# A change to a kernel

A Trainium2 kernel in raw Bass. Each change is traced through the code before it is run; then its result is given, and at the end why.

## The inputs

From the reference program:

~~~python
kernel_name = 'mk_gnn_resnorm_d2_gnn_r8_7e9587'
~~~

The reference program's inputs, by name, type and shape:

~~~text
x: float32 [12500, 96]
src: int32 [212500]
dst: int32 [212500]
edge_attr_96: float32 [212500, 96]
L0_gnn_W: float32 [96, 96]
L0_gnn_b: float32 [96]
L1_gnn_Wq: float32 [96, 96]
L1_gnn_bq: float32 [96]
L1_gnn_Wk: float32 [96, 96]
L1_gnn_bk: float32 [96]
L1_gnn_We: float32 [96, 96]
L1_gnn_be: float32 [96]
L1_gnn_Wv: float32 [96, 96]
L1_gnn_bv: float32 [96]
~~~

## The kernel

This version passes the check below. Parts that the changes do not touch are left out, as marked.

~~~python
from contextlib import ExitStack
import concourse.bass as bass
from concourse import mybir
from concourse.alu_op_type import AluOpType as ALU
FP32 = mybir.dt.float32
I32 = mybir.dt.int32
ACT = mybir.ActivationFunctionType
AX = mybir.AxisListType
DVE_ENGINE = mybir.EngineType.DVE
PE_ENGINE = mybir.EngineType.PE
POOL_ENGINE = mybir.EngineType.Pool
ACT_ENGINE = mybir.EngineType.Activation
SP_ENGINE = mybir.EngineType.SP
P = 128
NODES, EDGES, D, HEADS = 12500, 212500, 96, 8
HD = D // HEADS
NT = -(-NODES // P)
# ... lines 18 to 21 left out
PLAIN = 44
E0 = PLAIN * G * P
RUN = -(-(EDGES - E0) // P)
PADR = RUN * P - (EDGES - E0)
BLK = 11
CAP = BLK * P
# ... lines 28 to 34 stand in the diff
FULL = -(-NT // CT) - 1
NC = FULL + min(2, NT - FULL * CT)
PER = -(-(CN * EDGES) // (NODES * G * P))
# ... lines 38 to 41 left out
SLOTS = RINGC * CT
W0 = 2 * D
# ... lines 44 to 46 left out
RE = 4
# ... lines 48 to 53 left out
KV = D + W1
# ... lines 55 to 59 left out
def first_tile(c):
    return c * CT if c <= FULL else NT - 1
# ... lines 62 to 67 left out
WIDE = {"turn": 1, "copy": 2, "out": 3, "stats": 4, "root": 4, "norm": 6, "turn_x1": 7, "copy_x1": 7, "project": 8,
        "evict": 8, "turn1": 2, "quot1": 2, "stats1": 3, "norm1": 5, "root1": 5}
NEAR = {"turn": 0, "copy": 0, "out": 1, "stats": 2, "root": 1, "norm": 3, "turn_x1": 3, "copy_x1": 2, "project": 3,
        "evict": 3, "turn1": 1, "quot1": 1, "stats1": 2, "norm1": 3, "root1": 3}
def last0(c):
    if c == NC - 1:
        return NG0 - 1
    edge = (min(CN * (c + 1), (NT - 1) * P) * EDGES) // NODES
    at = edge // (G * P)
    if edge > E0:
# ... lines 78 to 87 stand in the diff
    return last_group(c) + (WIDE if c < FULL - 1 else NEAR)[name]
def build(nc, x, src_pt, dst_pt, first, run_src_in, run_dst_in, run_first_in, ids, edge_t, w0, wqkv, we, out):
    ctx = ExitStack()
    with ctx:
        def sb(name, shape, dt=FP32):
            return ctx.enter_context(nc.sbuf_tensor(name, shape, dt))
        def ps(name, shape, dt=FP32):
            return ctx.enter_context(nc.psum_tensor(name, shape, dt))
        def sem(name):
            return ctx.enter_context(nc.semaphore(name))
# ... lines 98 to 102 left out
        x1 = sb("x1", [P, NT, D])
        sums0 = sb("sums0", [P, SLOTS * W0])
        sums1 = sb("sums1", [W1, SW])
        rows = sb("rows", [P, R1, G, KV])
        src_i = sb("src_i", [P, NG * G], I32)
        rel = sb("rel", [P, NG, G])
        lane = sb("lane", [P, NG0, G])
        src_c = sb("src_c", [P, NC0 * G], I32)
        own = sb("own", [P, CT, W0])
# ... lines 112 to 118 stand in the diff
        worst = sb("worst", [P, 1])
        top2 = sb("top2", [1, 1])
        flag2 = sb("flag2", [1, 1], I32)
        base = sb("base", [P, NG], I32)
        slot = sb("slot", [1, NG], I32)
        halves = sb("halves", [1, NG0, 2], I32)
# ... lines 125 to 130 left out
        late = sb("late", [P, RE * 2 * D + 2 * G * D + 2 * G * W1 + 2 * CT * D])
        score = sb("score", [P, 2, G, HEADS])
        merged = sb("merged", [P, CT, D])
        mt = sb("mt", [D + 1, CN])
        x1t = sb("x1t", [D + 1, CN])
        qkv = sb("qkv", [P, 2, CT, D + KV])
        ys = sb("ys", [P, CT, D])
# ... lines 138 to 145 left out
        ident = sb("ident", [P, P])
        zeros = sb("zeros", [P, 3 * D])
        ones = sb("ones", [1, P])
        w0_sb = sb("w0_sb", [D + 1, D])
        wqkv_sb = sb("wqkv_sb", [D + 1, D + KV])
        we_sb = sb("we_sb", [D + 1, D])
        xmax = sb("xmax", [P, XP])
        both = sb("both", [P, 2])
# ... lines 154 to 162 left out
        vals = late[:, ends[2]:ends[3]].rearrange("p (a b c) -> p a b c", b=G, c=W1)
        outs = late[:, ends[3]:ends[4]].rearrange("p (a b c) -> p a b c", b=CT, c=D)
        spread = qkv[:, :, :, :].rearrange("p a b c -> p (a b c)")
        beside = rows[:, :, :, :].rearrange("p a b c -> p (a b c)")[:, R0 * G * D:R0 * G * D + RUN]
        run_dst = late[:, RUN:2 * RUN + 1].bitcast(I32)
        packed = late[:, 0:RUN].bitcast(I32)
# ... lines 169 to 179 stand in the diff
        base_f = spread[0:1, RUN + 64 + NG0:RUN + 64 + NG0 + NC0]
        ahead0 = ahead[0:1, 0:NG0]
        xr = rows[:, :, :, :].rearrange("p a b c -> p (a b c)")[:, 0:R0 * G * D].rearrange(
            "p (a b c) -> p a b c", b=G, c=D)
        dst_i = qkv[:, :, :, :].rearrange("p a b c -> p (a b c)")[:, 0:NG * G].bitcast(I32)
        line = qkv[0:1, :, :, :].rearrange("p a b c -> p (a b c)")
        e_ids = line[:, 0:2 * P].bitcast(I32)
        e_state, e_row, e_diff, e_query, e_proj, e_prod = (
            line[:, lo:hi] for lo, hi in ((3 * D, 6 * D), (6 * D, 6 * D + KV), (9 * D, 11 * D), (11 * D, 12 * D),
# ... lines 189 to 191 left out
        banks = ps("banks", [P, 8, 512])
        ps_sum0 = [banks[:, b, 0:W0] for b in range(2)]
# ... lines 194 to 205 stand in the diff
        ps_q = [banks[:, 2 + b, 0:G * D] for b in range(2)]
        ps_t = banks[:, 4, 0:2 * P]
        ps_sum1 = [banks[0:W1, 5 + b, 0:WIN] for b in range(2)]
        ps_iota = [banks[:, 5 + b, WIN:2 * WIN] for b in range(2)]
        ps_exp = [banks[:, 5 + b, 2 * WIN:2 * WIN + G * HEADS].rearrange("p (a b) -> p a b", b=HEADS)
# ... lines 211 to 226 left out
        s_runs = sem("s_runs")
        s_packed = sem("s_packed")
        s_turned = sem("s_turned")
        s_list = sem("s_list")
# ... lines 231 to 245 left out
        s_add = sem("s_add")
# ... lines 247 to 252 left out
        s_mt = sem("s_mt")
        s_yx = sem("s_yx")
# ... lines 255 to 260 left out
        s_norm = sem("s_norm")
        s_xtr = sem("s_xtr")
        s_x1t = sem("s_x1t")
        s_qkv = sem("s_qkv")
        s_ev = sem("s_ev")
        s_kvw = [sem(f"s_kvw{b}") for b in range(2)]
        s_qrw = [sem(f"s_qrw{b}") for b in range(2)]
        s_pad = sem("s_pad")
        s_row1 = [sem(f"s_row1_{r}") for r in range(R1)]
        s_ea = [sem(f"s_ea{r}") for r in range(RE)]
# ... lines 271 to 334 left out
        def ring(c):
            return (first_tile(c) % SLOTS) * P
        def slots(c, n):
            lo = (first_tile(c) % SLOTS) * W0
            return sums0[:, lo:lo + n * W0].rearrange("p (k c) -> p k c", c=W0)
        block = ctx.enter_context(nc.Block())
        @block.sync
        def _(sp):
            def store_tables(c):
                b, n = c % 2, tiles_of_chunk(c)
                sp.wait_ge(s_ev, first_tile(c) + n)
# ... lines 346 to 351 stand in the diff
                b, n = c % 2, tiles_of_chunk(c)
                sp.wait_ge(s_y2, c + 1)
                sp.dma_start(out[:, first_tile(c):first_tile(c) + n, :], outs[:, b, 0:n, :]).then_inc(s_out[b], 16)
            def tables_written():
                for b in range(2):
                    sp.wait_ge(s_kvw[b], 16 * ((NC + 1 - b) // 2))
                    sp.wait_ge(s_qrw[b], 16 * ((NC + 1 - b) // 2))
            sp.dma_start(src_i[:, 0:R0 * G], src_pt[:, 0:R0 * G]).then_inc(s_src[0], 16)
            sp.dma_start(dst_i[:, :], dst_pt).then_inc(s_dst, 16)
            sp.dma_start(base[:, :], first.to_broadcast([P, NG])).then_inc(s_dst, 16)
# ... lines 362 to 365 left out
            sp.dma_start(w0_sb[:, :], w0).then_inc(s_w, 16)
            sp.dma_start(wqkv_sb[:, 0:2 * D], wqkv[:, 0:2 * D]).then_inc(s_w, 16)
# ... lines 368 to 370 left out
            sp.dma_start(run_dst[:, :], run_dst_in).then_inc(s_runs, 16)
            sp.dma_start(packed[:, :], run_src_in).then_inc(s_runs, 16)
            sp.dma_start(run_first[:, :], run_first_in.to_broadcast([P, P])).then_inc(s_runs, 16)
            sp.wait_ge(s_init, 1)
            sp.dma_start(query[NT * P:NT * P + P, :], zeros[:, 0:D]).then_inc(s_pad, 16)
            def edge_by_edge(gathers, s_edge, s_loaded, s_done, s_stored, state, new_state, before_tile=None):
                with sp.Fori(0, NG) as g:
                    for k in range(G):
# ... lines 379 to 384 left out
                        with sp.Fori(0, P) as u:
# ... lines 386 to 389 left out
                            for to, table, which in gathers:
                                sp.dma_start(to, table[bass.ds(rows_of[which], 1), :]).then_inc(s_loaded, 16)
# ... lines 392 to 431 left out
            with sp.If(unequal(sp, SP_ENGINE)):
                flat0 = state0.rearrange("(k p) c -> p k c", p=P)
                flat1 = state1.rearrange("(k p) c -> p k c", p=P)
                sp.dma_start(flat0, zeros[:, :].unsqueeze(1).to_broadcast([P, NT, 3 * D])).then_inc(s_prep, 16)
                sp.dma_start(flat1, zeros[:, 0:W1].unsqueeze(1).to_broadcast([P, NT, W1])).then_inc(s_prep, 16)
# ... lines 437 to 439 left out
                for c in range(NC):
                    lo, n, at = first_tile(c) * P, tiles_of_chunk(c), first_tile(c) // CT
# ... lines 442 to 447 left out
                def project(g, k):
# ... lines 449 to 458 left out
                for c in range(NC):
                    lo, n, at = first_tile(c) * P, tiles_of_chunk(c) * P, first_tile(c) // CT
                    if at >= RINGC:
                        sp.wait_ge(s_zero1, at - RINGC + 2)
                    with nc.allow_non_contiguous_dma(reason="the ordered path turns its rows over"):
                        sp.dma_start(sums1[:, ring(c):ring(c) + n],
                                     state1[lo:lo + n, :].rearrange("n c -> c n")).then_inc(s_back1, 16)
                    store_out(c)
                sp.nop(nofuse=True)
            for b in range(2):
                sp.wait_ge(s_out[b], 16 * ((NC + 1 - b) // 2))
        @block.gpsimd
        def _(pool):
            pool.iota(iota_i[:, :], pattern=[[1, P]], base=0, channel_multiplier=0).then_inc(s_const, 1)
            pool.memset(ident[:, :], 1.0).then_inc(s_const, 1)
# ... lines 474 to 504 left out
            with pool.If(1 - unequal(pool, POOL_ENGINE)):
                pool.wait_ge(s_list, 1)
# ... lines 507 to 509 left out
                for b in range(2):
                    pool.wait_ge(s_kvw[b], 16 * ((NC + 1 - b) // 2))
# ... lines 512 to 524 left out
        def _(pe):
            pe.wait_ge(s_const, 4)
            pe.wait_ge(s_both, 2)
            for j in range(2):
                last = nc.tensor.transpose(ps_misc[0:1, j * P:(j + 1) * P], both[:, j:j + 1], ident[:, :])
            last.then_inc(s_flat, 1)
            pe.wait_ge(s_top, 1)
            pe.wait_ge(s_init, 1)
            nc.tensor.matmul(ps_misc[:, 2 * P:2 * P + 1], ones[:, :], top1[:, 2:3], start=True,
# ... lines 534 to 550 stand in the diff
                if c:
                    pe.wait_ge(s_x1t, c)
                for u in range(tiles_of_chunk(c)):
                    last = nc.tensor.transpose(ps_xt[:, u * P:(u + 1) * P], x1[:, first_tile(c) + u, :], ident[:, :])
                last.then_inc(s_xtr, 1)
            def project_nodes(c):
                pe.wait_ge(s_x1t, c + 1)
                for u in range(tiles_of_chunk(c)):
# ... lines 559 to 566 stand in the diff
                    pe.wait_ge(s_fold1, c // RINGC)
                if c:
                    pe.wait_ge(s_quot, c)
                for u in range(tiles_of_chunk(c)):
                    lo = ring(c) + u * P
                    last = nc.tensor.transpose(ps_z[:, u, :], sums1[:, lo:lo + P], ident[0:W1, 0:W1])
# ... lines 573 to 579 left out
                last.then_inc(s_sum, 1)
            with pe.If(1 - irregular(pe, PE_ENGINE)):
# ... lines 582 to 589 stand in the diff
                    nc.tensor.matmul(ps_base, ones[:, :], base_f, start=True, stop=True).then_inc(s_based, 1)
                def turn_worst():
                    pe.wait_ge(s_worst, 1)
# ... lines 593 to 599 stand in the diff
                    if g == 39:
                        turn_worst()
                pe.nop(nofuse=True)
            with pe.If(1 - unequal(pe, PE_ENGINE)):
                def node_stages(at):
                    for c in range(NC):
# ... lines 606 to 613 left out
                for g in range(PLAIN, NG0):
                    sum_rows(g)
                    node_stages(g - 1)
                for at in range(NG0 - 1, NG0 + 9):
                    node_stages(at)
# ... lines 619 to 625 stand in the diff
                    for u in range(tiles_of_group(g)):
                        last = nc.tensor.matmul(ps_e[b][:, u * D:(u + 1) * D], ea[:, r, u, :], we_sb[:, :],
# ... lines 628 to 687 left out
        def _(act):
            def copy_merged(c):
                n = tiles_of_chunk(c) * P
# ... lines 691 to 697 stand in the diff
                if c:
                    act.wait_ge(s_norm, c)
                nc.scalar.activation(std[:, 0:n], inv[:, 0:n], ACT.Sqrt).then_inc(s_std, 1)
            def copy_turned(c):
                n = tiles_of_chunk(c) * P
                act.wait_ge(s_xtr, c + 1)
                if c:
                    act.wait_ge(s_qkv, first_tile(c))
                nc.scalar.copy(x1t[0:D, 0:n], ps_xt[:, 0:n]).then_inc(s_x1t, 1)
            def copy_projected(c, n):
                if c >= 2:
                    act.wait_ge(s_kvw[c % 2], 16 * (c // 2))
# ... lines 710 to 717 stand in the diff
                nc.scalar.activation(std[:, 0:n], inv[:, 0:n], ACT.Sqrt).then_inc(s_std1, 1)
            act.wait_ge(s_init, 1)
# ... lines 720 to 737 left out
            with act.If(1 - unequal(act, ACT_ENGINE)):
                def own_terms(c):
# ... lines 740 to 742 left out
                    nc.scalar.activation(own[:, 0:n, D:W0], x1[:, first_tile(c):first_tile(c) + n, :],
                                         ACT.Relu).then_inc(s_ownr, 1)
                    act.wait_ge(s_ownr, c + 1)
                    nc.scalar.activation(own[:, 0:n, 0:D], own[:, 0:n, D:W0], ACT.Exp,
# ... lines 747 to 753 stand in the diff
                        if stage0(c, "root") == at:
                            root(c)
                        if stage0(c, "copy_x1") == at:
                            copy_turned(c)
                        if stage0(c, "evict") == at:
# ... lines 759 to 765 left out
                def copy_onehot(g):
                    act.wait_ge(s_tr1, g + 1)
                    nc.scalar.copy(onehot_t[:, g % 2, :, :].rearrange("p a b -> p (a b)"), ps_t).then_inc(s_oht, 1)
# ... lines 769 to 785 left out
            with act.If(unequal(act, ACT_ENGINE)):
# ... lines 787 to 794 left out
                with act.Fori(0, NG * G) as t:
                    act.wait_ge(s_proj, t + 1)
                    nc.scalar.copy(prod[:, 0, 0, :], ps_e[0][:, 0:D]).then_inc(s_pcp, 1)
# ... lines 798 to 804 left out
        def _(dve):
            chain = [0]
            def link(ins):
                chain[0] += 1
                ins.then_inc(s_dve, 1)
                dve.wait_ge(s_dve, chain[0])
# ... lines 811 to 824 left out
            V.memset(every[:, :, D:W0], 0.0).then_inc(s_zero, 1)
# ... lines 826 to 838 left out
            late = shift + last_group(FULL) + 1
# ... lines 840 to 858 left out
            V.tensor_reduce(both[:, 1:2], lim[:, :], AX.X, ALU.max).then_inc(s_both, 1)
            def make_onehot0(g):
                n = G
                V.tensor_tensor(onehot[:, g % RO, 0:n, :], ps_lane[(g + 1) % 2].unsqueeze(1).to_broadcast([P, n, P]),
                                lane[:, g, 0:n].unsqueeze(2).to_broadcast([P, n, P]), ALU.is_equal).then_inc(s_oh, 1)
            def make_onehot1(g):
                n = tiles_of_group(g)
                V.tensor_tensor(onehot1[:, g % RO, 0:n, :], ps_iota[g % 2].unsqueeze(1).to_broadcast([P, n, WIN]),
                                rel[:, g, 0:n].unsqueeze(2).to_broadcast([P, n, WIN]), ALU.is_equal).then_inc(s_oh1, 1)
# ... lines 868 to 871 left out
            V.tensor_reduce(both[:, 0:1], xmax[:, :], AX.X, ALU.max).then_inc(s_both, 1)
            dve.wait_ge(s_flat, 1)
            link(V.tensor_reduce(top1[:, 0:2], ps_misc[0:1, 0:2 * P].rearrange("p (a b) -> p a b", b=P), AX.X, ALU.max))
            V.tensor_scalar(top1[:, 2:3], top1[:, 0:1], 0.0, -1.0, ALU.max, ALU.mult).then_inc(s_top, 1)
# ... lines 876 to 879 left out
            def scale_weights():
                dve.wait_ge(s_w, 64)
                V.tensor_scalar(wqkv_sb[:, 0:D], wqkv_sb[:, 0:D], float(HD) ** -0.5, None, ALU.mult).then_inc(s_wi, 1)
            def messages(c):
# ... lines 884 to 892 stand in the diff
                V.tensor_tensor(held, held, weighted, ALU.mult).then_inc(s_ma, 1)
                dve.wait_ge(s_ma, 2 * c + 2)
                V.tensor_tensor(to, held, x1[:, first_tile(c):first_tile(c) + n, :], ALU.add).then_inc(s_msg, 1)
                if first_tile(c) + SLOTS < NT:
                    V.memset(total, TINY)
                    V.memset(weighted, 0.0).then_inc(s_zero, 1)
            def node_stats(c):
                n = tiles_of_chunk(c)
# ... lines 901 to 907 stand in the diff
                last.then_inc(s_bn, 1)
                dve.wait_ge(s_bn, c + 1)
# ... lines 910 to 913 left out
                V.tensor_scalar(inv[:, 0:n], mv[:, 0:n, 1], EPS_LN, None, ALU.add).then_inc(s_ve, 1)
# ... lines 915 to 922 left out
            def quotients(c):
# ... lines 924 to 929 left out
                V.tensor_scalar(zr[:, 0:n, :], z[:, :, :, HD], EPS_Z, None, ALU.add).then_inc(s_zr, 1)
# ... lines 931 to 933 left out
                V.tensor_tensor(ys[:, 0:n, :].rearrange("p k (h d) -> p k h d", d=HD),
                                z[:, :, :, 0:HD],
                                zr[:, 0:n, :].unsqueeze(3).to_broadcast([P, n, HEADS, HD]), ALU.mult).then_inc(s_quot, 1)
                dve.wait_ge(s_quot, c + 1)
                V.tensor_tensor(ys[:, 0:n, :], ys[:, 0:n, :], x1[:, first_tile(c):first_tile(c) + n, :], ALU.add).then_inc(s_res, 1)
            def out_stats(c):
# ... lines 940 to 949 left out
                V.tensor_scalar(inv[:, 0:n], mv[:, 0:n, 1], EPS_LN, None, ALU.add).then_inc(s_ve1, 1)
# ... lines 951 to 960 left out
            def weigh_rows(g):
                b = g % 2
                dve.wait_ge(s_exp, g + 1)
                V.scalar_tensor_tensor(out=ex[:, b, :, D:2 * D], in0=ps_relu[b][:, :, :], scalar=EPS_MSG,
                                       in1=ex[:, b, :, 0:D], op0=ALU.add, op1=ALU.mult).then_inc(s_p, 1)
# ... lines 966 to 970 left out
            def add_rows(g, low, high):
                dve.wait_ge(s_sum, g + 1)
                if g:
                    dve.wait_ge(s_add, g)
                else:
                    dve.wait_ge(s_zero, 1)
                acc = sums0[0:WIN, bass.ds(low, W0)]
                V.tensor_tensor(acc, acc, ps_sum0[g % 2][0:WIN, :], ALU.add)
                acc = sums0[WIN:P, bass.ds(high, W0)]
# ... lines 980 to 1027 stand in the diff
                        lift_movers()
                    if at == 1:
                        leave_others()
                    if at == 2:
                        set_movers(k)
                    if at == 2 and k + 1 < BITS:
                        find_movers(k + 1)
                    if at == 3:
                        lift_movers()
# ... lines 1037 to 1046 stand in the diff
                            last = V.memset(done0[:, last0(c) + 1:hi], CN * (c + 1) if c < FULL else (NT - 1) * P)
# ... lines 1048 to 1075 stand in the diff
                        V.tensor_reduce(bound[0:1, 7:8], ahead0, AX.X, ALU.min)
                        V.tensor_scalar(halves[:, PLAIN:NG0, 1], base0[:, PLAIN:NG0], 7, SLOTS - 1,
                                        ALU.arith_shift_right, ALU.bitwise_and)
                    if g == 35:
                        link(V.tensor_scalar(halves[:, PLAIN:NG0, 0], base0[:, PLAIN:NG0], WIN, None, ALU.add))
# ... lines 1081 to 1090 left out
                    if g == 38:
# ... lines 1092 to 1102 left out
                        V.tensor_reduce(worst[:, :], bound[:, :], AX.X, ALU.max).then_inc(s_worst, 1)
# ... lines 1104 to 1112 left out
                for g in range(PLAIN):
                    weigh_rows(g)
                    if g:
                        if (g - 1) % 2 == 0:
                            ats = slot_values(g - 1)
# ... lines 1118 to 1126 stand in the diff
                ats = slot_values(PLAIN - 2)
                add_rows(PLAIN - 1, ats[2], ats[3])
            with dve.If(irregular(dve, DVE_ENGINE)):
                V.tensor_copy(flag2[:, :], flag[:, :]).then_inc(s_flag2, 1)
            with dve.If(1 - unequal(dve, DVE_ENGINE)):
                def add_own(c, n_added):
                    n = tiles_of_chunk(c)
                    part = own[:, 0:n, 0:D]
                    dve.wait_ge(s_own, c + 1)
                    if c < RINGC:
                        link(V.tensor_tensor(part, part, unlike[:, c * CT:c * CT + n].unsqueeze(2).to_broadcast(
                            [P, n, D]), ALU.mult))
                    link(V.scalar_tensor_tensor(out=own[:, 0:n, D:W0], in0=own[:, 0:n, D:W0], scalar=EPS_MSG,
                                                in1=part, op0=ALU.add, op1=ALU.mult))
                    dve.wait_ge(s_add, n_added)
                    V.tensor_tensor(slots(c, n), slots(c, n), own[:, 0:n, :], ALU.add).then_inc(s_owned, 1)
                    dve.wait_ge(s_owned, c + 1)
                def copy_projected_end():
                    c, u, k = NC - 1, tiles_of_chunk(NC - 1) - 1, NT - 1
                    if c >= 2:
# ... lines 1147 to 1160 stand in the diff
                            node_norm(c)
                for g in range(PLAIN, NG0 + 1):
                    if g < NG0:
                        weigh_rows(g)
                    if g == PLAIN + 1:
# ... lines 1166 to 1178 left out
                def key_products(g):
# ... lines 1180 to 1182 left out
                    V.tensor_tensor(prod[:, b, 0:n, :], rows[:, r, 0:n, 0:D],
                                    ps_q[b][:, 0:n * D].rearrange("p (a b) -> p a b", b=D), ALU.mult).then_inc(s_pk, 1)
                def weigh_values(g):
                    b, r, n = g % 2, g % R1, tiles_of_group(g)
                    dve.wait_ge(s_exp1, g + 1)
                    V.tensor_tensor(vals[:, b, 0:n, :].rearrange("p a (h e) -> p a h e", e=HV),
                                    rows[:, r, 0:n, D:KV].rearrange("p a (h e) -> p a h e", e=HV),
                                    ps_exp[b][:, 0:n, :].unsqueeze(3).to_broadcast([P, n, HEADS, HV]),
                                    ALU.mult).then_inc(s_vals, 1)
                def edge_scores(g):
                    b, n = g % 2, tiles_of_group(g)
                    dve.wait_ge(s_pk, g + 1)
                    V.tensor_tensor(prod[:, b, 0:n, :], prod[:, b, 0:n, :],
                                    ps_e[b][:, 0:n * D].rearrange("p (a b) -> p a b", b=D), ALU.mult).then_inc(s_pe, 1)
                def add_values(g, at):
# ... lines 1198 to 1203 left out
                    V.tensor_tensor(acc, acc, ps_sum1[g % 2], ALU.add).then_inc(s_add1, 1)
                def head_sums(g):
                    b, n = g % 2, tiles_of_group(g)
                    dve.wait_ge(s_pe, g + 1)
                    V.tensor_reduce(score[:, b, 0:n, :], prod[:, b, 0:n, :].rearrange("p a (h d) -> p a h d", d=HD),
                                    AX.X, ALU.add).then_inc(s_red, 1)
# ... lines 1210 to 1218 left out
                def out_stages(at):
                    for c in range(NC):
# ... lines 1221 to 1225 left out
                            out_stats(c)
                        if stage(c, "norm1") == at:
# ... lines 1228 to 1234 stand in the diff
                make_onehot1(0)
                make_onehot1(1)
# ... lines 1237 to 1254 left out
            with dve.If(unequal(dve, DVE_ENGINE)):
# ... lines 1256 to 1258 left out
                with dve.Fori(0, NG * G * P) as n:
                    dve.wait_ge(s_load, n * 32 + 32)
                    V.tensor_scalar(m, m, 0.0, EPS_MSG, ALU.max, ALU.add).then_inc(s_one, 1)
# ... lines 1262 to 1264 left out
                    V.tensor_tensor(e_diff[:, 0:D], top, e_prod, ALU.subtract).then_inc(s_one, 1)
                    V.tensor_tensor(e_diff[:, D:2 * D], m, e_prod, ALU.subtract).then_inc(s_diff, 1)
# ... lines 1267 to 1271 left out
                    V.tensor_tensor(m, m, e_diff[:, D:2 * D], ALU.mult).then_inc(s_one, 1)
                    dve.wait_ge(s_one, n * 5 + 4)
                    V.tensor_tensor(weight, weight, e_diff[:, D:2 * D], ALU.add).then_inc(s_one, 1)
                    V.tensor_tensor(weighted, weighted, m, ALU.add).then_inc(s_new, 1)
# ... lines 1276 to 1284 left out
                dve.wait_ge(s_norm, NC)
                e_score = e_prod[:, 0:HEADS]
                with dve.Fori(0, NG * G * P) as n:
                    dve.wait_ge(s_load1, n * 64 + 64)
                    V.tensor_tensor(e_query, e_query, e_row[:, 0:D], ALU.mult).then_inc(s_one1, 1)
                    dve.wait_ge(s_one1, n * 4 + 1)
                    V.tensor_tensor(e_query, e_query, e_proj, ALU.mult).then_inc(s_one1, 1)
                    dve.wait_ge(s_one1, n * 4 + 2)
                    V.tensor_reduce(e_score, e_query.rearrange("p (h d) -> p h d", d=HD), AX.X, ALU.add).then_inc(s_one1, 1)
# ... lines 1294 to 1296 left out
                    V.tensor_tensor(e_row[:, D:KV].rearrange("p (h e) -> p h e", e=HV),
                                    e_row[:, D:KV].rearrange("p (h e) -> p h e", e=HV),
                                    e_score.unsqueeze(2).to_broadcast([1, HEADS, HV]), ALU.mult).then_inc(s_one1, 1)
                    dve.wait_ge(s_one1, n * 4 + 4)
                    V.tensor_tensor(e_state[:, 0:W1], e_state[:, 0:W1], e_row[:, D:KV], ALU.add).then_inc(s_new1, 1)
# ... lines 1302 to 1308 left out
def kernel(x, src, dst, edge_attr_96, L0_gnn_W, L0_gnn_b, L1_gnn_Wq, L1_gnn_bq, L1_gnn_Wk, L1_gnn_bk,
# ... lines 1310 to 1319 left out
    run_dst = np.concatenate([dst[E0:], spare.astype(dst.dtype)])
    run_dst = np.stack([run_dst[p * RUN:(p + 1) * RUN + 1] for p in range(P)])
# ... lines 1322 to 1347 left out
~~~

## The check

Each version is built for the chip and then run in the instruction-level simulator with its race detector on. The run must end, and the outputs must be finite and agree with the reference within bounds. A version can fail by a data race, a semaphore race, a deadlock, NaN or inf, wrong values, a read of memory that it has not written, or a refusal by the build. The simulator fills memory that was never written with NaN and refuses most reads of bytes that still belong to an earlier tile. The race detector takes semaphore waits and drains, with what follows from them, as order. Queue order serves between TensorE's matmuls and transposes, except in the row-tile case below; on another engine it does not order a compute instruction's write after an earlier compute instruction's read, whatever the distance. It also counts as data races, when nothing orders them, two engines on one PSUM bank and 32-partition quadrant, reads included; two matmuls from different row tiles of one tiling mode into one bank and quadrant; and two Pool instructions in which different Q7 cores both read or both write the same 16 partitions, the cores being counted from each operand's start partition. A wait on an engine's compute instruction covers its earlier compute instructions. Most reads of SBUF or PSUM bytes last written under another tensor's name are refused, padding included.

## Change 1, to the kernel above

~~~diff
--- before.py
+++ after.py
@@ -28,7 +28,8 @@
 NC0 = P * BLK // G
 NG0 = PLAIN + NC0
 BITS = 7
-LOW = 14
+LOW = 15
+HERE = 2 ** (LOW - 1)
 WIN = 64
 CT = 4
 CN = CT * P
@@ -78,10 +79,10 @@
         run, kept = divmod(edge - E0, RUN)
         at = PLAIN + (run * CAP + kept * (EDGES - NODES) // EDGES) // (G * P)
     return max(at + (LAG if c < FULL - 1 else 0), PLAIN + 2 + 8 * c)
-def at0(c):
-    return last0(c) if c < NC - 1 else max(NG0 - 1, last0(FULL) + 3)
+LAST = {"turn": 0, "copy": -1, "out": 0, "stats": 1, "root": 0, "norm": 3, "turn_x1": 3, "copy_x1": 0, "project": 3,
+        "evict": 3}
 def stage0(c, name):
-    return at0(c) + (WIDE if c < FULL - 1 else NEAR)[name]
+    return last0(c) + (WIDE if c < FULL - 1 else NEAR if c < NC - 1 else LAST)[name]
 def wraps(c):
     return 0 < c <= FULL and c % RINGC == 0
 def stage(c, name):
@@ -112,7 +113,6 @@
         node_i = sb("node_i", [P, SLOTS], I32)
         unlike = sb("unlike", [P, SLOTS])
         run_first = sb("run_first", [P, P], I32)
-        run_first_f = sb("run_first_f", [P, P])
         own_first = sb("own_first", [P, 1])
         base0 = sb("base0", [1, NG0], I32)
         bound = sb("bound", [P, 8])
@@ -169,11 +169,8 @@
         packed_f = late[:, 0:RUN]
         step_to = beside
         bit = beside.bitcast(I32)
-        moved = spread[:, 0:RUN + 2 ** (BITS - 1)].bitcast(I32)
-        stays = late[:, RUN:2 * RUN].bitcast(I32)
-        listed = beside[:, 0:CAP].bitcast(I32)
+        moved = spread[:, 0:RUN + 2 ** (BITS - 1)]
         dst_c = late[:, RUN:RUN + CAP].bitcast(I32)
-        lane_c = spread[:, 0:CAP].bitcast(I32)
         span_c = spread[:, 0:CAP]
         empty = late[:, 0:CAP]
         done0 = spread[0:1, RUN + 64:RUN + 64 + NG0].bitcast(I32)
@@ -194,12 +191,17 @@
         ps_lane = [banks[:, b, W0:W0 + P] for b in range(2)]
         ps_mt = banks[0:D, 2, :]
         ps_relu = [banks[:, 6 + b, 0:G * D].rearrange("p (a b) -> p a b", b=D) for b in range(2)]
-        ps_run = [banks[:, 2 + j, 0:min(4, BLK - 4 * j) * P] for j in range(-(-BLK // 4))]
-        ps_base = banks[:, 5, 0:NC0]
+        wide_f = banks[:, 2:6, :].rearrange("p a b -> p (a b)")
+        wide = wide_f.bitcast(I32)
+        ps_first = banks[:, 5, 0:P]
+        ps_base = banks[:, 5, P:P + NC0]
         ps_worst = banks[0:1, 4, 3 * P:4 * P]
         ps_y = banks[:, 2, 0:CT * D].rearrange("p (a b) -> p a b", b=D)
         ps_merged = banks[:, 3, 0:CT * D].rearrange("p (a b) -> p a b", b=D)
         ps_xt = banks[0:D, 3, :]
+        ps_merged_end = banks[:, 0, W0 + P:W0 + P + D].unsqueeze(1)
+        ps_y_end = banks[:, 0, W0 + P + D:W0 + P + 2 * D].unsqueeze(1)
+        ps_mt_end = banks[0:D, 1, W0 + P:W0 + 2 * P]
         ps_qkv = [banks[:, 4 + b, 0:D + KV] for b in range(2)]
         ps_misc = banks[:, 7, :]
         ps_e = [banks[:, b, 0:G * D] for b in range(2)]
@@ -346,6 +348,8 @@
                 lo, hi = first_tile(c) * P, (first_tile(c) + n) * P
                 sp.dma_start(key_value[lo:hi, :].rearrange("(k p) c -> p k c", p=P),
                              qkv[:, b, 0:n, D:D + KV]).then_inc(s_kvw[b], 16)
+                if c == NC - 1:
+                    sp.wait_ge(s_ev, NT + 1)
                 sp.dma_start(query[lo:hi, :].rearrange("(k p) c -> p k c", p=P),
                              qkv[:, b, 0:n, 0:D]).then_inc(s_qrw[b], 16)
             def store_out(c):
@@ -534,17 +538,19 @@
                              stop=True).then_inc(s_spread, 1)
             def turn_merged(c):
                 pe.wait_ge(s_msg, c + 1)
-                if c:
+                if 0 < c < NC - 1:
                     pe.wait_ge(s_yx, c)
+                to = ps_mt if c < NC - 1 else ps_mt_end
                 for u in range(tiles_of_chunk(c)):
-                    last = nc.tensor.transpose(ps_mt[:, u * P:(u + 1) * P], merged[:, u, :], ident[:, :])
+                    last = nc.tensor.transpose(to[:, u * P:(u + 1) * P], merged[:, u, :], ident[:, :])
                 last.then_inc(s_mtr, 1)
             def nodes_out(c):
                 if c == 0:
                     pe.wait_ge(s_wi, 1)
                 pe.wait_ge(s_mt, c + 1)
+                to = ps_y if c < NC - 1 else ps_y_end
                 for u in range(tiles_of_chunk(c)):
-                    last = nc.tensor.matmul(ps_y[:, u, :], mt[:, u * P:(u + 1) * P], w0_sb[:, :], start=True, stop=True)
+                    last = nc.tensor.matmul(to[:, u, :], mt[:, u * P:(u + 1) * P], w0_sb[:, :], start=True, stop=True)
                 last.then_inc(s_y, 1)
             def turn_nodes(c):
                 pe.wait_ge(s_norm, c + 1)
@@ -559,8 +565,9 @@
                     k = first_tile(c) + u
                     if k >= 2:
                         pe.wait_ge(s_ev, k - 1)
-                    nc.tensor.matmul(ps_qkv[k % 2], x1t[:, u * P:(u + 1) * P], wqkv_sb[:, :],
-                                     start=True, stop=True).then_inc(s_qkv, 1)
+                    for lo, hi in ((0, D + KV),) if k < NT - 1 else ((D, D + KV), (0, D)):
+                        nc.tensor.matmul(ps_qkv[k % 2][:, lo:hi], x1t[:, u * P:(u + 1) * P], wqkv_sb[:, lo:hi],
+                                         start=True, stop=True).then_inc(s_qkv, 1)
             def turn_sums(c, n_added):
                 pe.wait_ge(s_add1, n_added)
                 if wraps(c):
@@ -582,8 +589,7 @@
                 def turn_runs():
                     pe.wait_ge(s_packed, 1)
                     for i in range(BLK):
-                        last = nc.tensor.transpose(ps_run[i // 4][:, (i % 4) * P:(i % 4 + 1) * P],
-                                                   packed_f[:, i * P:(i + 1) * P], ident[:, :])
+                        last = nc.tensor.transpose(wide_f[:, i * P:(i + 1) * P], packed_f[:, i * P:(i + 1) * P], ident[:, :])
                     last.then_inc(s_turned, 1)
                 def spread_base():
                     pe.wait_ge(s_basef, 1)
@@ -593,7 +599,7 @@
                     nc.tensor.transpose(ps_worst, worst[:, :], ident[:, :]).then_inc(s_worst_t, 1)
                 for g in range(PLAIN):
                     sum_rows(g)
-                    if g == 27:
+                    if g == 28:
                         turn_runs()
                     if g == 34:
                         spread_base()
@@ -619,7 +625,7 @@
                 pe.wait_ge(s_add, NG0)
                 pe.wait_ge(s_norm, NC)
                 pe.wait_ge(s_x1t, NC)
-                pe.wait_ge(s_ev, NT)
+                pe.wait_ge(s_ev, NT + 1)
                 def edge_products(g):
                     b, r = g % 2, g % RE
                     pe.wait_ge(s_ea[r], 16 * (g // RE + 1))
@@ -691,7 +697,7 @@
                 act.wait_ge(s_mtr, c + 1)
                 if c:
                     act.wait_ge(s_y, c)
-                nc.scalar.copy(mt[0:D, 0:n], ps_mt[:, 0:n]).then_inc(s_mt, 1)
+                nc.scalar.copy(mt[0:D, 0:n], (ps_mt if c < NC - 1 else ps_mt_end)[:, 0:n]).then_inc(s_mt, 1)
             def root(c):
                 n = tiles_of_chunk(c)
                 act.wait_ge(s_var, c + 1)
@@ -710,8 +716,9 @@
                     act.wait_ge(s_qrw[c % 2], 16 * (c // 2))
                 for u in range(n):
                     k = first_tile(c) + u
-                    act.wait_ge(s_qkv, k + 1)
-                    nc.scalar.copy(qkv[:, c % 2, u, :], ps_qkv[k % 2]).then_inc(s_ev, 1)
+                    parts = 1 if k < NT - 1 else 2
+                    act.wait_ge(s_qkv, k + parts)
+                    nc.scalar.copy(qkv[:, c % 2, u, :], ps_qkv[k % 2]).then_inc(s_ev, parts)
             def root1(c):
                 n = tiles_of_chunk(c)
                 act.wait_ge(s_var1, c + 1)
@@ -747,7 +754,7 @@
                                          bias=gneg[:, :]).then_inc(s_own, 1)
                 def node_stages(at):
                     for c in range(NC):
-                        if at0(c) - 4 == at:
+                        if last0(c) - 4 == at:
                             own_terms(c)
                         if stage0(c, "copy") == at:
                             copy_merged(c)
@@ -884,9 +891,10 @@
                 n = tiles_of_chunk(c)
                 total, weighted = slots(c, n)[:, :, 0:D], slots(c, n)[:, :, D:W0]
                 to = merged[:, 0:n, :]
-                held = ps_merged[:, 0:n, :]
+                held = ps_merged[:, 0:n, :] if c < NC - 1 else ps_merged_end
                 if c:
                     dve.wait_ge(s_mtr, c)
+                if 0 < c < NC - 1:
                     dve.wait_ge(s_x1t, c)
                 V.reciprocal(held, total).then_inc(s_ma, 1)
                 dve.wait_ge(s_ma, 2 * c + 1)
@@ -901,7 +909,7 @@
                 dve.wait_ge(s_y, c + 1)
                 if c:
                     dve.wait_ge(s_norm, c)
-                V.tensor_tensor(ys[:, 0:n, :], ps_y[:, 0:n, :], x1[:, first_tile(c):first_tile(c) + n, :], ALU.add).then_inc(s_yx, 1)
+                V.tensor_tensor(ys[:, 0:n, :], (ps_y if c < NC - 1 else ps_y_end)[:, 0:n, :], x1[:, first_tile(c):first_tile(c) + n, :], ALU.add).then_inc(s_yx, 1)
                 dve.wait_ge(s_yx, c + 1)
                 for u in range(n):
                     last = V.bn_stats(bn[:, u, :], ys[:, u, :])
@@ -980,48 +988,50 @@
                 V.tensor_tensor(acc, acc, ps_sum0[g % 2][WIN:P, :], ALU.add).then_inc(s_add, 1)
             with dve.If(1 - irregular(dve, DVE_ENGINE)):
                 def find_ends(g):
+                    if g == 1:
+                        dve.wait_ge(s_runs, 48)
+                        V.tensor_copy(ps_first, run_first[:, :])
+                        link(V.tensor_copy(wide_f[:, 0:RUN + 1], run_dst))
                     if g == 2:
-                        dve.wait_ge(s_runs, 48)
-                        link(V.tensor_tensor(step_to, run_dst[:, 1:RUN + 1], run_dst[:, 0:RUN], ALU.subtract))
+                        link(V.tensor_tensor(step_to, wide_f[:, 1:RUN + 1], run_dst[:, 0:RUN], ALU.subtract))
                     if g == 3:
-                        link(V.tensor_tensor(spread[:, 0:RUN], packed, run_dst[:, 0:RUN], ALU.is_equal))
+                        link(V.tensor_tensor(wide_f[:, 0:RUN], wide_f[:, 0:RUN], packed, ALU.is_equal))
                     if g == 4:
-                        link(V.tensor_tensor(spread[:, 0:RUN], step_to, spread[:, 0:RUN], ALU.is_gt))
+                        link(V.tensor_tensor(spread[:, 0:RUN], step_to, wide_f[:, 0:RUN], ALU.is_gt))
                     if g == 5:
                         V.tensor_reduce(bound[:, 0:1], spread[:, 0:RUN], AX.X, ALU.max)
                     if g == 6:
                         V.tensor_reduce(bound[:, 1:2], step_to, AX.X, ALU.min)
-                        V.tensor_copy(run_first_f[:, :], run_first[:, :])
                         V.tensor_tensor(bound[:, 2:3], run_dst[:, RUN - PADR:RUN - PADR + 1], run_dst[:, 0:1],
                                         ALU.subtract)
                         link(V.tensor_copy(own_first[:, :], run_dst[:, 0:1]))
                     if g == 7:
-                        link(V.tensor_scalar(run_dst[:, 0:RUN], run_dst[:, 0:RUN], own_first[:, :], float(2 ** LOW),
+                        link(V.tensor_scalar(wide_f[:, 0:RUN], run_dst[:, 0:RUN], own_first[:, :], float(2 ** LOW),
                                              ALU.subtract, ALU.mult))
-                        link(V.scalar_tensor_tensor(out=packed, in0=packed, scalar=1.0, in1=run_dst[:, 0:RUN],
-                                                    op0=ALU.add, op1=ALU.add))
                     if g == 8:
-                        V.memset(moved[:, RUN:RUN + 2 ** (BITS - 1)], 0)
-                        link(V.scalar_tensor_tensor(out=packed, in0=step_to, scalar=0.0, in1=packed,
+                        link(V.scalar_tensor_tensor(out=wide_f[:, 0:RUN], in0=packed, scalar=float(HERE),
+                                                    in1=wide_f[:, 0:RUN], op0=ALU.add, op1=ALU.add))
+                    if g == 9:
+                        V.memset(moved[:, RUN:RUN + 2 ** (BITS - 1)], 0.0)
+                        link(V.scalar_tensor_tensor(out=wide[:, 0:RUN], in0=step_to, scalar=0.0, in1=wide_f[:, 0:RUN],
                                                     op0=ALU.is_equal, op1=ALU.mult))
-                        V.tensor_reduce(bound[:, 3:4], packed[:, RUN - PADR:RUN], AX.X, ALU.max)
+                        V.tensor_reduce(bound[:, 3:4], wide[:, RUN - PADR:RUN], AX.X, ALU.max)
                 def find_movers(k):
-                    link(V.tensor_scalar(bit, packed, 2 ** (LOW + k), None, ALU.bitwise_and))
+                    link(V.tensor_scalar(bit, wide[:, 0:RUN], 2 ** (LOW + k), None, ALU.bitwise_and))
                 def lift_movers():
-                    link(V.scalar_tensor_tensor(out=moved[:, 0:RUN], in0=bit, scalar=0.0, in1=packed,
+                    link(V.scalar_tensor_tensor(out=moved[:, 0:RUN], in0=bit, scalar=0.0, in1=wide[:, 0:RUN],
                                                 op0=ALU.is_gt, op1=ALU.mult))
                 def leave_others():
-                    link(V.tensor_tensor(stays, packed, moved[:, 0:RUN], ALU.subtract))
+                    link(V.tensor_tensor(wide[:, 0:RUN], wide[:, 0:RUN], moved[:, 0:RUN], ALU.subtract))
                 def set_movers(k):
-                    to = packed if k < BITS - 1 else packed_f
-                    last = V.tensor_tensor(to, stays, moved[:, 2 ** k:2 ** k + RUN], ALU.add)
-                    if k == BITS - 1:
-                        last.then_inc(s_packed, 1)
+                    if k < BITS - 1:
+                        link(V.tensor_tensor(wide[:, 0:RUN], wide[:, 0:RUN], moved[:, 2 ** k:2 ** k + RUN], ALU.add))
+                    else:
+                        V.tensor_tensor(packed_f, wide[:, 0:RUN], moved[:, 2 ** k:2 ** k + RUN],
+                                        ALU.add).then_inc(s_packed, 1)
                         dve.wait_ge(s_packed, 1)
-                    else:
-                        link(last)
                 def close_up(g):
-                    pair, at = divmod(g - 9, 5)
+                    pair, at = divmod(g - 10, 5)
                     k = 2 * pair
                     if at == 0:
                         find_movers(k)
@@ -1037,10 +1047,10 @@
                     if at == 4:
                         leave_others()
                         set_movers(k + 1)
+                listed = wide[:, 0:CAP].rearrange("q (i p) -> q i p", p=P)
                 def list_edges(g):
-                    if g == 27:
+                    if g == 28:
                         V.tensor_reduce(bound[:, 4:5], packed_f[:, CAP:RUN], AX.X, ALU.max)
-                    if g == 28:
                         V.memset(done0[:, 0:last0(0) + 1], 0)
                         for c in range(NC - 1):
                             hi = last0(c + 1) + 1
@@ -1048,28 +1058,27 @@
                         link(last)
                     if g == 29:
                         dve.wait_ge(s_turned, 1)
-                        for j, part in enumerate(ps_run):
-                            n = min(4, BLK - 4 * j)
-                            last = V.tensor_copy(listed.rearrange("q (p i) -> q i p", i=BLK)[:, 4 * j:4 * j + n, :],
-                                                 part.rearrange("q (i p) -> q i p", p=P))
-                        link(last)
+                        link(V.tensor_copy(wide[:, 0:CAP], wide_f[:, 0:CAP]))
                     if g == 30:
-                        link(V.tensor_scalar(dst_c, listed, LOW, None, ALU.arith_shift_right))
+                        V.tensor_scalar(src_c[:, :].rearrange("q (p i) -> q i p", i=BLK), listed, HERE - 1, None,
+                                        ALU.bitwise_and).then_inc(s_list, 1)
+                    if g == 31:
+                        link(V.tensor_scalar(dst_c.rearrange("q (p i) -> q i p", i=BLK), listed, LOW, None,
+                                             ALU.arith_shift_right))
                         link(V.tensor_tensor(dst_c.rearrange("q (p i) -> q p i", i=BLK),
                                              dst_c.rearrange("q (p i) -> q p i", i=BLK),
-                                             run_first_f[:, :].unsqueeze(2).to_broadcast([P, P, BLK]), ALU.add))
-                    if g == 31:
-                        link(V.tensor_scalar(src_c[:, :], listed, 2 ** LOW - 1, None, ALU.bitwise_and))
-                        V.tensor_scalar(src_c[:, :], src_c[:, :], -1, 0, ALU.add, ALU.max).then_inc(s_list, 1)
+                                             ps_first.unsqueeze(2).to_broadcast([P, P, BLK]), ALU.add))
                     if g == 32:
-                        V.tensor_scalar(lane_c, dst_c, P - 1, None, ALU.bitwise_and)
-                        link(V.tensor_scalar(empty, listed, 0, -1000.0, ALU.is_equal, ALU.mult))
+                        link(V.tensor_scalar(empty.rearrange("q (p i) -> q i p", i=BLK), listed, 0, -1000.0,
+                                             ALU.is_equal, ALU.mult))
+                        link(V.tensor_scalar(wide[:, 0:CAP], dst_c, P - 1, None, ALU.bitwise_and))
                     if g == 33:
                         heads = dst_c[0:1, :].rearrange("q (a b) -> q a b", b=G)[:, :, 0]
                         V.tensor_copy(base_f, heads).then_inc(s_basef, 1)
                         V.tensor_copy(base0[:, PLAIN:NG0], heads)
                         link(V.tensor_copy(base0[:, 0:PLAIN], base[0:1, 0:PLAIN]))
-                        V.tensor_tensor(lane[:, PLAIN:NG0, :].rearrange("p a b -> p (a b)"), lane_c, empty, ALU.add)
+                        V.tensor_tensor(lane[:, PLAIN:NG0, :].rearrange("p a b -> p (a b)"), wide[:, 0:CAP], empty,
+                                        ALU.add)
                     if g == 34:
                         link(V.tensor_tensor(ahead0, base0[:, :], done0, ALU.subtract))
                         V.tensor_reduce(bound[0:1, 6:7], ahead0, AX.X, ALU.max)
@@ -1118,9 +1127,9 @@
                         k = 2 * ((g - 1) % 2)
                         add_rows(g - 1, ats[k], ats[k + 1])
                     make_onehot0(g + 2)
-                    if g < 9:
+                    if g < 10:
                         find_ends(g)
-                    elif g < 27:
+                    elif g < 28:
                         close_up(g)
                     else:
                         list_edges(g)
@@ -1147,14 +1156,17 @@
                         dve.wait_ge(s_kvw[c % 2], 16 * (c // 2))
                         dve.wait_ge(s_qrw[c % 2], 16 * (c // 2))
                     dve.wait_ge(s_qkv, k + 1)
-                    V.tensor_copy(qkv[:, c % 2, u, :], ps_qkv[k % 2]).then_inc(s_ev, 1)
+                    V.tensor_copy(qkv[:, c % 2, u, D:D + KV], ps_qkv[k % 2][:, D:D + KV]).then_inc(s_ev, 1)
+                    dve.wait_ge(s_qkv, k + 2)
+                    V.tensor_copy(qkv[:, c % 2, u, 0:D], ps_qkv[k % 2][:, 0:D]).then_inc(s_ev, 1)
                 def node_stages(at):
                     for c in range(NC):
-                        if at0(c) - 1 == at:
-                            add_own(c, min(at + 1, NG0))
-                        if at0(c) == at:
-                            dve.wait_ge(s_add, min(at + 1, NG0))
+                        if last0(c) - 1 == at:
+                            add_own(c, at + 1)
+                        if last0(c) == at:
+                            dve.wait_ge(s_add, at + 1)
                             messages(c)
+                    for c in range(NC):
                         if stage0(c, "stats") == at:
                             node_stats(c)
                         if stage0(c, "norm") == at:
@@ -1228,7 +1240,7 @@
                             out_norm(c)
                 dve.wait_ge(s_sum, NG0)
                 dve.wait_ge(s_norm, NC)
-                dve.wait_ge(s_ev, NT)
+                dve.wait_ge(s_ev, NT + 1)
                 for b in range(2):
                     V.tensor_copy(ps_iota[b], iota_w[:, 0:WIN]).then_inc(s_iota, 1)
                 dve.wait_ge(s_iota, 2)
~~~

### Trace

1. Hunks, in the diff's order.
 - LOW 14→15, new HERE = 16384. `at0` is replaced by `last0` plus a LAST table for chunk NC-1.
 - `run_first_f`, `stays`, `lane_c` and the old `listed` go; `moved` becomes fp32.
 - PSUM: `wide_f`/`wide` on banks 2-5, `ps_first` in bank 5 cols 0-127, `ps_base` in cols 128 on. The last chunk gets `ps_merged_end`, `ps_y_end` (bank 0) and `ps_mt_end` (bank 1).
 - sync: `store_tables` adds a wait on s_ev NT+1 for the last chunk.
 - PE: the last chunk skips s_yx and uses the end banks. The projection of tile NT-1 is split into two matmuls. `turn_runs` moves to g 28.
 - ACT: `ps_mt_end`; `copy_projected` uses parts.
 - DVE: messages and stats use the end banks. The list work moves to `wide` and `close_up` shifts one group. `copy_projected_end` is in two halves, and `node_stages` has two loops.

2. Constants. NT = 98. `ps_t` of 2P columns beside WIN = 64 fits G = 4. Then E0 = 22528, RUN = 1485, CAP = 1408, NC0 = 352, NG0 = 396. With CT = 4, FULL = 24 and NC = 26; chunk 24 is tile 96, chunk 25 is tile 97. `wide_f[:, 0:RUN+1]` reaches column 1485, inside banks 2-4. `ps_base` ends at column 480 of bank 5. Each transpose of `turn_runs` is 128 aligned columns, so it stays in one bank.

3. Does any VectorE instruction take two PSUM tensors? The Trainium skill says the second would read as zeros. g 2: `wide_f` with `run_dst`. g 3: `wide_f` with `packed`. g 4: `step_to` with `wide_f`. g 8: `packed` with `wide_f`. g 9: `step_to` with `wide_f`. Movers: `bit` or `moved` with `wide`. g 31: `dst_c` with `ps_first`. g 33: `wide` with `empty`. Each has one PSUM input, and all outputs there are 4-byte.

4. Packing arithmetic. An entry is rel*32768 + 16384 + src, with src < 12500, so the low part stays below 32768. With rel < 128 the total is under 2^22, exact in fp32. `listed & 16383` gives src, and an empty entry gives 0. Find, lift, leave and set are each linked. The values agree.

5. List timing. `close_up(g)` for g 10..27: the first trip is pair 0, at 0; g 27 gives divmod(17, 5) = (3, 2), so `set_movers(6)` increments s_packed. PE waits for it after `sum_rows(28)`, and DVE waits s_turned at g 29 after its g 28 work. No cycle. PE's transposes follow s_packed, which covers DVE's earlier `wide` accesses. At g 32 the linked `empty` read precedes the overwrite of `wide`. Bank 5: the last `ps_first` read at g 31 is covered by s_basef before PE writes `ps_base`.

6. Schedule of the end. last0(24): edge 12416*17 = 211072; divmod(188544, 1485) = (126, 1434); (177408 + 1349)//512 = 349, so 393. last0(25) = 395. Chunk 24: copy 393, out 394, root 394, stats 395, copy_x1 395, norm 396, turn_x1 396, project 396, evict 396. Chunk 25: copy 394, turn/out 395, root 395, copy_x1 395, stats 396, norm/turn_x1/project/evict 398.

7. Deadlock on ACT? Its order is root(24), copy(25), copy_x1(24), root(25), copy_x1(25), evict(24). root(24) needs DVE stats(24), after messages(25). copy(25) needs PE turn(25). copy_x1(24) needs norm(24) and turn_x1(24). root(25) needs stats(25), which needs s_y 26 from out(25). copy_x1(25) needs s_xtr 26 after norm(25), and s_qkv 97 from project(24), which waits s_x1t 25 and s_ev 95. All can proceed; ACT's surrounding loop is left out.

8. Are s_ev increments still ordered? Chunk 24's eviction on ACT now follows copy_x1(25), since 396 > 395. PE project(25) waits s_x1t 26 and s_ev 96, neither of which covers that eviction. DVE's `copy_projected_end` waits s_qkv 98 and increments s_ev, so DVE's and ACT's increments are unordered. sync's `sp.wait_ge(s_ev, first_tile(c) + n)` with 97 could be met by DVE's increment. That is a semaphore race, possible on the printed lines; the evict body is left out.

9. The split projection for k = 97. `for lo, hi in ... ((D, D + KV), (0, D))` issues two matmuls into `ps_qkv[1]`, which is bank 5, all 128 partitions, and each increments s_qkv. No wait stands between them. The first brings s_qkv to 98, the second to 99.
 DVE does `dve.wait_ge(s_qkv, k + 1)`, that is 98, then reads `ps_qkv[k % 2][:, D:D + KV]` from bank 5. Only afterwards does it wait for 99. Does anything keep the second matmul off bank 5 during that read? PE waits on nothing after the first matmul, and DVE does not wait for the second. The columns are disjoint (96-295 against 0-95), but the Trainium skill on PSUM places the collision at bank and quadrant, disjoint columns included. So PE's write and DVE's read share four quadrants unordered. Followed to a failure.

10. The other end banks. `ps_merged_end` and `ps_y_end` both lie in bank 0. messages(25) waits s_add 396, so earlier PE sums there are over. out(25) writes after s_mt 26, behind s_mtr and s_msg, so behind DVE's held reads; `node_stats` waits s_y 26. `ps_mt_end` in bank 1 is written after s_msg 26 and read by ACT after s_mtr 26. The columns fit: W0 + P + 2D = 512.

11. Weighing. The list rewrite and end banks hold on the printed lines. Two faults remain: the unordered s_ev increments, and the bank 5 conflict between the second half-projection and DVE's early copy. The conflict is in plain view, holds on any schedule, and its read precedes DVE's s_ev increment. The forecast is a data race reported as a PSUM bank conflict, with the semaphore race behind it.

Verdict before the run: it fails with a data race (chance of passing: 8 in 100).

### Result

The version failed with a data race.

~~~text
PsumBankConflict: PSUM bank conflict (core 0): DVE READ(banks) and the earlier PE WRITE(banks) both use PSUM bank 5, partitions 0-31, and nothing orders them: the earlier instruction is PE instruction #1993 and engine DVE is only synchronized with PE instructions through #1992.
Prior Instruction I-20222 :  PE Matmult out=[dt.float32@banks_set+2560:[[4096, 128], [1, 96]]] in=[dt.float32@wqkv_sb_set:[[296, 97], [1, 96]], dt.float32@x1t_set:[[512, 97], [1, 128]]] start_tensor_calc=True stop_tensor_calc=True tile_size=(128, 128) tile_position=(0, 0)  update:S[s_qkv]++1
Current Instruction I-42510 : DVE TensorCopy wait:S[s_qkv]>=98 out=[dt.float32@qkv_set+1280:[[2368, 128], [1, 200]]] in=[dt.float32@banks_set+2656:[[4096, 128], [1, 200]]]  update:S[s_ev]++1
~~~

## Trying a fix

Step 9 found it: DVE's TensorCopy, waiting only s_qkv>=98, reads bank 5 (columns 96-295) beside PE #1993, the [1, 96] half. The first copy needs s_qkv 99. Step 8's second fault needs s_ev 97 before DVE's first increment; both waits belong in `copy_projected_end`.

~~~diff
--- before.py
+++ after.py
@@ -1156,7 +1156,7 @@
                         dve.wait_ge(s_kvw[c % 2], 16 * (c // 2))
                         dve.wait_ge(s_qrw[c % 2], 16 * (c // 2))
-                    dve.wait_ge(s_qkv, k + 1)
+                    dve.wait_ge(s_ev, k)
+                    dve.wait_ge(s_qkv, k + 2)
                     V.tensor_copy(qkv[:, c % 2, u, D:D + KV], ps_qkv[k % 2][:, D:D + KV]).then_inc(s_ev, 1)
-                    dve.wait_ge(s_qkv, k + 2)
                     V.tensor_copy(qkv[:, c % 2, u, 0:D], ps_qkv[k % 2][:, 0:D]).then_inc(s_ev, 1)
                 def node_stages(at):
~~~

At s_qkv 99 both matmuls are finished, so neither DVE copy meets a PE write in bank 5. At s_ev 97 ACT's eviction of tile 96 is done, so DVE's two increments follow every counted one. ACT reaches that eviction without needing DVE's copies, so no cycle shows on the printed lines. Keys and values are still copied and stored before queries. A fault in the left-out stage calls, or one hidden later, is the remaining risk. Chance of passing: 84 in 100.

The patched version passed the check.

The pass confirms that the two waits together suffice in the simulator; the patched version was not run on a chip. The `s_qkv` wait cures the bank conflict. The `s_ev` wait was not tested alone, so the need for it is not proven by a run. The patch gives up the overlap of the key and value copy with the second matmul, and holds that copy behind ACT's eviction of tile 96. The separate copies and stores remain.

## Why change 1 failed

The deciding rule is in the Trainium skill's PSUM page: two engines must be kept apart per bank and 32-partition quadrant. Before change 1 a single matmul filled all 296 columns before `s_qkv` reached 98, so DVE's one wait covered the whole product.

A chip would be exposed too: the page measured wrong reads and error 1004 when such accesses overlap. No wait stands between the second matmul and DVE's read, so they may overlap; this was not run on a chip.

The trace in hindsight. Step 9 decided it and holds; step 6's groups recount to 393 and 395.

Step 8's second fault was not reported, since the conflict stopped the run first. By the order that step 8 gives for ACT, its reasoning holds: DVE's increment was ordered neither after sync's wait for 97 nor after the increments which that wait counted. The patched version puts it after the latter with `dve.wait_ge(s_ev, k)`. Steps 7 and 8 rested on left-out ACT lines; step 2 inferred G = 4, and step 4 assumed rel < 128. The pass bears on steps 3, 5, 7 and 10 for the simulator only.

To carry over. When one matmul into a PSUM bank is split in two so that a reader can start on the first half, check that the second half goes to another bank or other quadrants, that the reader waits for both, or that the second matmul waits for the reader. Disjoint columns do not separate PE and DVE.
